# A change to a kernel

A Trainium2 kernel in raw Bass. Each change is traced through the code before it is run; then its result is given, and at the end why.

## The inputs

From the reference program:

~~~python
kernel_name = 'mk_xattn_ffn_d2_seqx_r8_a82b44'
~~~

The reference program's inputs, by name, type and shape:

~~~text
x: float32 [4, 256, 128]
ctx_1024: float32 [4, 512, 128]
mask_BxS2_bf1: bool [4, 512]
mask_1xSxS2_ff0: float32 [1, 256, 512]
L0_xattn_ln_x_g: float32 [128]
L0_xattn_ln_x_b: float32 [128]
L0_xattn_ln_l_g: float32 [128]
L0_xattn_ln_l_b: float32 [128]
L0_xattn_qn_g: float32 [64]
L0_xattn_kn_g: float32 [64]
L0_xattn_Wq: float32 [128, 1024]
L0_xattn_Wkv: float32 [128, 2048]
L0_xattn_Wout: float32 [1024, 128]
L0_xattn_bout: float32 [128]
L0_ffn_group_centroids: float32 [8, 128]
L0_ffn_expert_centroids: float32 [32, 128]
L0_ffn_bias: float32 [32]
L0_ffn_wg: float32 [32, 128, 256]
L0_ffn_wu: float32 [32, 128, 256]
L0_ffn_wd: float32 [32, 256, 128]
L0_ffn_sg: float32 [128, 256]
L0_ffn_su: float32 [128, 256]
L0_ffn_sd: float32 [256, 128]
L1_xattn_kernel_q: float32 [1, 1, 128, 128]
L1_xattn_kernel_k: float32 [1, 1, 128, 128]
L1_xattn_kernel_v: float32 [1, 1, 128, 128]
L1_xattn_bias_q: float32 [128]
L1_xattn_bias_k: float32 [128]
L1_xattn_bias_v: float32 [128]
L1_ffn_Wr: float32 [128, 32]
L1_ffn_br: float32 [32]
L1_ffn_Wg_s: float32 [128, 64]
L1_ffn_bg_s: float32 [64]
L1_ffn_Wu_s: float32 [128, 64]
L1_ffn_bu_s: float32 [64]
L1_ffn_Wd_s: float32 [64, 128]
L1_ffn_bd_s: float32 [128]
L1_ffn_Wg: float32 [32, 128, 64]
L1_ffn_bg: float32 [32, 64]
L1_ffn_Wu: float32 [32, 128, 64]
L1_ffn_bu: float32 [32, 64]
L1_ffn_Wd: float32 [32, 64, 128]
L1_ffn_bd: float32 [32, 128]
~~~

## The kernel

This version passes the check below. Parts that the changes do not touch are left out, as marked.

~~~python
from contextlib import ExitStack
import concourse.bass as bass
from concourse import mybir
def build(nc, A, out):
    f32, bf16, u8, u32 = mybir.dt.float32, mybir.dt.bfloat16, mybir.dt.uint8, mybir.dt.uint32
    ALU = mybir.AluOpType
    ACT = mybir.ActivationFunctionType
    AX = mybir.AxisListType
    P = 128
    NB, S, D = A["x"].shape
    SC = A["ctx_1024"].shape[1]
    XT = NB * S // P
    CT = NB * SC // P
    CTB = SC // P
    QT = S // P
    KT = CTB + QT
    NKEY = KT * P
    DH = A["L0_xattn_qn_g"].shape[0]
    INNER = A["L0_xattn_Wq"].shape[1]
    HP = INNER // P
    NP = NB * HP
    HA = DH + 2
    NE, _, HID = A["L0_ffn_wg"].shape
    NG = A["L0_ffn_group_centroids"].shape[0]
    EG = NE // NG
    K0 = 4
    CAP = int(NB * S / NE * K0 * 1.25)
    HCAP = CAP // 2
    HT = HID // P
    RING = 8
    E2, _, I2 = A["L1_ffn_Wg"].shape
    K1 = 8
    PR = E2 // 2
    NHALF = NB * S // 512
    BIG_NEG = -1.0e30
    ctx = ExitStack()
    with ctx:
        def sb(name, shape, dt=f32):
            return ctx.enter_context(nc.sbuf_tensor(name, shape, dt))
        def sem(name):
            return ctx.enter_context(nc.semaphore(name))
        slots_in = nc.dram_tensor("slots_in", (NE * CAP, D), f32, kind="Internal").ap()
        slots_out = nc.dram_tensor("slots_out", (NE * CAP, D), f32, kind="Internal").ap()
        ident = sb("ident", [P, P])
        ident_b = sb("ident_b", [P, P], bf16)
        earlier = sb("earlier", [P, P], bf16)
# ... lines 47 to 57 left out
        q_scale = sb("q_scale", [HA, 1])
# ... lines 59 to 97 left out
        kT = [sb(f"kT{p}", [HA, 2, NKEY]) for p in range(2)]
        qT = [sb(f"qT{p}", [HA, 2, S]) for p in range(2)]
        kTb = sb("kTb", [HA, 2, NKEY], bf16)
        qTb = sb("qTb", [HA, 2, S], bf16)
# ... lines 102 to 105 left out
        o_tok = [sb(f"o_tok{p}", [P, QT, P]) for p in range(2)]
# ... lines 107 to 162 left out
        PS = ctx.enter_context(nc.psum_tensor("PS", [P, 8, 512], f32))
# ... lines 164 to 179 left out
        ss_done, kn_done, cast_done = (sem(n) for n in "ss_done kn_done cast_done".split())
        w_filled, w_act, w_dve = sem("w_filled"), sem("w_act"), sem("w_dve")
        m_filled, m_read, neg_done = sem("m_filled"), sem("m_read"), sem("neg_done")
        st_done, exp_done, pv_done, o_done, rc_done = (
            sem(n) for n in "st_done exp_done pv_done o_done rc_done".split())
        ln_in, ln_stats, ln_rstd, ln_norm, ln_T, ln_evac = (
            sem(n) for n in "ln_in ln_stats ln_rstd ln_norm ln_T ln_evac".split())
# ... lines 187 to 205 left out
        f_slot = [sem(f"f_slot{r}") for r in range(4)]
        out_ready, out_stored = sem("out_ready"), sem("out_stored")
        SETUP = ([("vec", "dve")] + [("ctx_raw", "act")] * 4 + [("kp", "act")] * 4
                 + [("vp", "dve")] * 4 + [("cent", "dve")]
                 + [("lat", "dve")] * 2 + [("ctx_n", "dve")] * 4 + [("ff0", "act")] * 2)
        def setup_emptied(f):
            who = SETUP[f - 8][1]
            return who, sum(1 for s in SETUP[:f - 7] if s[1] == who)
        def setup_own(kind, k):
            return [i for i, s in enumerate(SETUP) if s[0] == kind][k]
        def work_fills(s):
            v, k = s < NP - 1, s < NP - 2
            return (["V0", "V1"] * v + ["R1"] + ["OT"] * (s > 0) + ["T0", "T1"] * v + ["K0", "K1"] * k
                    + ["T2", "T3", "R0"] * v)
        PRO = ["K0", "K1", "V0", "V1", "T0", "T1", "T2", "T3", "R0", "K2", "K3"]
        E_BANK, M_BANK, W_BANK, O_BANK = 0, 2, 4, 6
        def by_dve(seq):
            return sum(1 for f in seq if f[0] == "T")
        def by_act(seq):
            return len(seq) - by_dve(seq)
        def work(n, s, name):
            seq = work_fills(s)
            k = seq.index(name)
            every, steady = work_fills(0), work_fills(1)
            short = len(steady) - len(work_fills(NP - 2)) if s == NP - 1 else 0
            def base(count, m):
                return (count(PRO) + count(every) - count(steady) + count(steady) * m - short if s > 0
                        else count(PRO))
            before = PRO if s == 0 else work_fills(s - 1)
            at = (before + seq)[:len(before) + k - 1]
            who = "dve" if at[-1][0] == "T" else "act"
            count = by_dve if who == "dve" else by_act
            free = (who, base(count if who == "act" else by_dve, n) - count(before) + count(at))
            if who == "dve" and short:
                free = (who, free[1] + short)
            dves = by_dve(PRO) + by_dve(steady) * n + by_dve(seq[:k + 1])
            return (base(len, n) + k + 1, W_BANK + (base(len, s) + k) % 2, base(by_act, n) + by_act(seq[:k + 1]),
                    dves, free)
        def work_pro(name):
            k = PRO.index(name)
            at = PRO[:k - 1]
            free = None if k < 2 else ("dve", by_dve(at)) if at[-1][0] == "T" else ("act", by_act(at))
            return k + 1, W_BANK + k % 2, by_act(PRO[:k + 1]), by_dve(PRO[:k + 1]), free
        def pairs(eng, pair):
            pair(0, 0)
            pair(1, 1)
            with eng.Fori(1, NP // 2 - 1) as q:
                pair(2 * q, 2)
                pair(2 * q + 1, 3)
            pair(NP - 2, NP - 2)
            pair(NP - 1, NP - 1)
        block = ctx.enter_context(nc.Block())
        @block.sync
        def _(sp):
            sp.dma_start(ctx_tok[:, 0:8, :], A["ctx_1024"].rearrange("b (t p) d -> p (b t) d", p=P)[:, 0:8, :]) \
                .then_inc(ld_ctx, 16)
            sp.dma_start(ctx_tok[:, 8:16, :], A["ctx_1024"].rearrange("b (t p) d -> p (b t) d", p=P)[:, 8:16, :]) \
                .then_inc(ld_ctx, 16)
# ... lines 264 to 289 left out
            def load_weights(e, r):
                sp.dma_start(w_g[r][:, :], A["L0_ffn_wg"][bass.ds(e, 1)].rearrange("a d h -> (a d) h")) \
                    .then_inc(w_slot[r], 16)
                sp.dma_start(w_u[r][:, :], A["L0_ffn_wu"][bass.ds(e, 1)].rearrange("a d h -> (a d) h")) \
                    .then_inc(w_slot[r], 16)
                sp.dma_start(w_d[r][:, :, :],
                             A["L0_ffn_wd"][bass.ds(e, 1)].rearrange("a (c p) d -> p (a c) d", p=P)) \
                    .then_inc(w_slot[r], 16)
            def load_slots(e, r):
                sp.dma_start(xe[r][:, :, :],
                             slots_in[bass.ds(e * CAP, CAP), :].rearrange("(c p) d -> p c d", p=HCAP)) \
                    .then_inc(x_slot[r], 16)
            def store_y(e, k):
                sp.wait_ge(y_evac, e + 1)
                sp.dma_start(slots_out[bass.ds(e * CAP, CAP), :].rearrange("(c p) d -> p c d", p=HCAP),
                             ye[k % 4][:, :, :]).then_inc(y_stored[k % 4], 16)
            for r in range(RING):
                load_weights(r, r)
            def copy_cur(m, p):
                sp.dma_start(act_cur[p][:, :], actT[:, bass.ds(m // HP, 1), :].rearrange("d a k -> d (a k)")) \
                    .then_inc(cur_done[p], 16)
            sp.wait_ge(s0_dve, sum(1 for s in SETUP if s[1] == "dve"))
            copy_cur(0, 0)
            copy_cur(1, 1)
            sp.wait_ge(w_filled, work_pro("V1")[0])
            copy_cur(2, 0)
            def copy_after(n, s):
                sp.wait_ge(w_filled, work(n, s, "V1")[0])
                copy_cur(n + 3, (s + 1) % 2)
            copy_after(0, 0)
# ... lines 320 to 336 left out
            def load_pair(j, r):
                dst = f_w[r]
                sp.dma_start(dst[:, 0, :, :], A["L1_ffn_Wg"][bass.ds(2 * j, 2)].rearrange("e d i -> d e i")) \
                    .then_inc(f_slot[r], 16)
                sp.dma_start(dst[:, 1, :, :], A["L1_ffn_Wu"][bass.ds(2 * j, 2)].rearrange("e d i -> d e i")) \
                    .then_inc(f_slot[r], 16)
                sp.dma_start(f_wd[r], A["L1_ffn_Wd"][bass.ds(2 * j, 2)].rearrange("e i d -> (e i) d")) \
                    .then_inc(f_slot[r], 16)
# ... lines 345 to 357 left out
        def _(pool):
            g = nc.gpsimd
            pool_n = [0]
            def link(ins):
                pool_n[0] += 1
                ins.then_inc(pool_step, 1)
                pool.wait_ge(pool_step, pool_n[0])
# ... lines 365 to 368 left out
            pool.wait_ge(consts_ready, 2)
            g.tensor_copy(ident_b[:, :], ident[:, :]).then_inc(consts_ready, 1)
            g.memset(kn_aug[:, :, :, :], 0.0).then_inc(consts_ready, 1)
            link(g.memset(ones_b[:, :], 1.0))
# ... lines 373 to 398 left out
            link(g.tensor_tensor(cent_n[:, :], cent_n[:, :], neg_half[0:NG + NE, 0:1], ALU.pow))
            g.tensor_scalar(cent[:, :], cent[:, :], cent_n[:, 0:1], None, ALU.mult).then_inc(cent_ready, 1)
            link(g.memset(pair_sel[:, :, :], 0.0))
            for s in range(3):
# ... lines 403 to 406 left out
            pool.wait_ge(consts_ready, 12)
            g.memset(kn_aug[:, 0:KT, :, DH:DH + 1], 1.0).then_inc(consts_ready, 1)
            g.memset(kn_aug[:, KT:KT + QT, :, DH + 1:DH + 2], 1.0).then_inc(consts_ready, 1)
            for p in range(2):
                g.memset(v_aug[p][:, :, :, DH:DH + 1], 1.0).then_inc(consts_ready, 1)
            pool.wait_ge(consts_ready, 16)
            def stand_alone():
                pool.sem_inc(pool_passed, 1)
            def norm_heads(m, t3_count):
                b = m // HP
                for j in range(2):
# ... lines 418 to 425 left out
                    if j == 0 and t3_count is not None:
                        pool.wait_ge(w_filled, t3_count)
                        stand_alone()
                    g.tensor_tensor(
# ... lines 430 to 438 left out
            def norm_of(n, s):
                norm_heads(n + 2, work(n, s, "T3")[0])
# ... lines 441 to 448 left out
            def ln_pow(k):
                pool.wait_ge(ln_stats, XT * (k + 1))
                link(g.tensor_scalar(ve[:, 0:XT], mv[:, 0:XT, 1], 1e-5, None, ALU.add))
                g.tensor_tensor(rstd[:, 0:XT], ve[:, 0:XT], neg_half[:, 0:XT], ALU.pow).then_inc(ln_rstd, 1)
            ln_pow(0)
            pool.wait_ge(ln_norm, XT)
            g.tensor_tensor(hsq[:, :, :], h_tok[:, :, :], h_tok[:, :, :], ALU.mult).then_inc(hsq_done, 1)
            pool.wait_ge(hsq_done, 2)
            link(g.tensor_scalar(rn[:, :], rn[:, :], 1e-24, None, ALU.max))
            g.tensor_tensor(rn[:, :], rn[:, :], neg_half[:, 0:XT], ALU.pow).then_inc(rn_done, 1)
            pool.wait_ge(slots_cleared, 16)
            pool.wait_ge(dest_ready, 2)
            for t in range(XT):
                for k in range(K0):
                    g.indirect_dma_start(
                        out=slots_in[:, :],
                        out_offset=bass.IndirectOffsetOnAxis(ap=dest_in[:, t, k:k + 1], axis=0),
                        in_=h_tok[:, t, :], in_offset=None,
                        bounds_check=NE * CAP - 1, oob_is_err=False).then_inc(scattered, 16)
            for r in range(4):
                pool.wait_ge(y_stored[r], 16 * NE // 4)
            for t in range(XT):
                for k in range(K0):
                    g.indirect_dma_start(
                        out=yg[:, t, k, :], out_offset=None, in_=slots_out[:, :],
                        in_offset=bass.IndirectOffsetOnAxis(ap=dest_out[:, t, k:k + 1], axis=0),
                        bounds_check=NE * CAP - 1, oob_is_err=False).then_inc(gathered[t], 16)
            ln_pow(1)
            for i in range(2 * NB):
                b, c = i // 2, i % 2
                pool.wait_ge(s2_relu, i + 1)
                g.tensor_tensor(lg[b % 2][:, 2 * c:2 * c + 2, :], lg[b % 2][:, 2 * c:2 * c + 2, :],
                                ff0T[:, 2 * c:2 * c + 2, :], ALU.add).then_inc(s2_masked, 1)
            ln_pow(2)
        @block.tensor
        def _(pe):
            t = nc.tensor
            def emptied(free):
                if free is not None:
                    pe.wait_ge(w_act if free[0] == "act" else w_dve, free[1])
            def setup_bank(f):
                if f >= 8:
                    who, n = setup_emptied(f)
                    pe.wait_ge(s0_act if who == "act" else s0_dve, n)
                return f % 8
            pe.wait_ge(consts_ready, 2)
            for f, (kind, _) in enumerate(SETUP):
                k = f - setup_own(kind, 0)
                bank = setup_bank(f)
                if kind == "vec":
                    pe.wait_ge(ld_rows, 16 * n_row_dmas)
                    pe.wait_ge(mask_cast, 1)
                    t.transpose(PS[:, bank, 0:48], vec_rows[:, :], ident[0:48, 0:48])
                    last = t.transpose(PS[:, bank, 64:64 + CT], mask_f[:, :], ident[0:CT, 0:CT])
                elif kind == "ctx_raw":
                    pe.wait_ge(ld_ctx, 32)
                    for i in range(4):
                        last = t.transpose(PS[:, bank, i * P:(i + 1) * P], ctx_tok[:, 4 * k + i, :], ident[:, :])
                elif kind == "kp":
                    pe.wait_ge(ld_k1, 48)
                    pe.wait_ge(s0_act, k + 1)
                    last = t.matmul(PS[:, bank, :], w_kqv1[:, 1, :], ctxT[:, 512 * k:512 * (k + 1)],
                                    start=True, stop=True)
                elif kind == "vp":
                    pe.wait_ge(s0_act, 4)
                    for i in range(4):
                        last = t.matmul(PS[:, bank, i * P:(i + 1) * P], ctxT[:, (4 * k + i) * P:(4 * k + i + 1) * P],
                                        w_kqv1[:, 2, :], start=True, stop=True)
                elif kind == "cent":
                    pe.wait_ge(cent_ready, 1)
                    last = t.transpose(PS[:, bank, 0:NG + NE], cent[:, :], ident[0:NG + NE, 0:NG + NE])
                elif kind == "lat":
                    pe.wait_ge(norm_x, 4 * k + 4)
                    for i in range(4):
                        last = t.transpose(PS[:, bank, i * P:(i + 1) * P], h_tok[:, 4 * k + i, :], ident[:, :])
                elif kind == "ctx_n":
                    pe.wait_ge(norm_ctx, 4 * k + 4)
                    for i in range(4):
                        last = t.transpose(PS[:, bank, i * P:(i + 1) * P], ctx_n[:, 4 * k + i, :], ident[:, :])
                elif kind == "ff0":
                    pe.wait_ge(ld_ff0, 16)
                    for i in range(CTB):
                        last = t.transpose(PS[:, bank, i * P:(i + 1) * P], ff0[:, k, i * P:(i + 1) * P], ident[:, :])
                last.then_inc(s0_filled, 1)
            pe.wait_ge(s0_act, sum(1 for s in SETUP if s[1] == "act"))
            pe.wait_ge(s0_dve, sum(1 for s in SETUP if s[1] == "dve"))
            def project(m, s, name, info):
                _, bank, _, _, free = info
                emptied(free)
                half = int(name[1]) % 2
                if name[0] == "K" and half == 0:
                    pe.wait_ge(cur_done[s % 2], (m - s % 2) * 8 + 16)
                cols = bass.ds(m % HP * P, P)
                for i in range(2 if name == "V1" else 4):
                    tile_i = 4 * half + i
                    a = 1 if name[0] == "V" else 2 if tile_i >= KT else 0
                    if tile_i >= KT:
                        tile_i -= QT
                    last = t.matmul(PS[:, bank, i * P:(i + 1) * P], act_cur[s % 2][:, tile_i * P:(tile_i + 1) * P],
                                    w_qkv[:, a, cols], start=True, stop=True)
                last.then_inc(w_filled, 1)
            def turn(m, name, info):
                _, bank, _, _, free = info
                emptied(free)
                j = int(name[1])
                if j < 2:
                    pe.wait_ge(kn_done, 3 * m + 2 + j)
                for i in range(4):
                    last = t.transpose(PS[0:HA, bank, i * P:(i + 1) * P],
                                       kn_aug[:, 4 * (j % 2) + i, j // 2, :], ident[:, :])
                last.then_inc(w_filled, 1)
            def maxima(n, h, js):
                for j in js:
                    qt, c = j // 2, j % 2
                    pe.wait_ge(cast_done, 2 * n + h + 1)
                    if not (isinstance(n, int) and 8 * n + 4 * h + j < 2):
                        pe.wait_ge(m_read, 8 * n + 4 * h + j - 1)
                    t.matmul(PS[:, M_BANK + j % 2, 0:NKEY // 2], qTb[:, h, qt * P:(qt + 1) * P],
                             kTb[:, h, c * (NKEY // 2):(c + 1) * (NKEY // 2)], start=True, stop=True) \
                        .then_inc(m_filled, 1)
            def shift_row(n, h, info):
                _, bank, _, _, free = info
                emptied(free)
                pe.wait_ge(neg_done, 2 * n + h + 1)
                for qt in range(QT):
                    last = t.matmul(PS[DH:DH + 1, bank, qt * P:(qt + 1) * P], negm[:, qt:qt + 1], ident_b[:, :],
                                    start=True, stop=True)
                last.then_inc(w_filled, 1)
            def by_act_before(n, s):
                return work(n, s, "R1")[2] - (3 if s < NP - 1 else 1)
            def scores(n, s, c, row_count):
                h, kc = c // 3, c % 3
                if kc == 0:
                    pe.wait_ge(w_act, row_count)
                if not (s == 0 and c < 2):
                    pe.wait_ge(exp_done, 6 * n + c - 1)
                for kt in range(2):
                    last = t.matmul(PS[:, E_BANK + c % 2, kt * S:(kt + 1) * S],
                                    kT[s % 2][:, h, (2 * kc + kt) * P:(2 * kc + kt + 1) * P],
                                    qT[s % 2][:, h, :], start=True, stop=True)
                last.then_inc(st_done, 1)
            def weigh(n, s, c):
                h, kc = c // 3, c % 3
                pe.wait_ge(exp_done, 6 * n + c + 1)
                if kc == 0 and s > 0:
                    pe.wait_ge(o_done, 2 * n + h - 1)
                for kt in range(2):
                    for qt in range(QT):
                        last = t.matmul(PS[:, O_BANK + h, qt * (DH + 1):(qt + 1) * (DH + 1)],
                                        pT[c % 2][:, kt, qt * P:(qt + 1) * P], v_aug[s % 2][:, 2 * kc + kt, h, :],
                                        start=(kc == 0 and kt == 0 and qt == 0), stop=(kc == 2 and kt == 1),
                                        skip_group_check=True)
                last.then_inc(pv_done, 1)
            def turn_out(n, s, info):
                _, bank, _, _, free = info
                emptied(free)
                pe.wait_ge(o_done, 2 * n + 2)
                for qt in range(QT):
                    last = t.transpose(PS[:, bank, qt * P:(qt + 1) * P], o_tok[s % 2][:, qt, :], ident[:, :])
                last.then_inc(w_filled, 1)
            pe.wait_ge(ld_qkv, 32)
            for name in ("K0", "K1", "V0", "V1"):
                project(0, 0, name, work_pro(name))
            for name in ("T0", "T1", "T2", "T3"):
                turn(0, name, work_pro(name))
            maxima(0, 0, range(4))
            shift_row(0, 0, work_pro("R0"))
            for name in ("K2", "K3"):
                project(1, 1, name, work_pro(name))
            def pair(n, s):
                def w(name):
                    return work(n, s, name)
                last, kq = s > NP - 2, s < NP - 2
                if s > 0:
                    weigh(n - 1, s - 1, 5)
                scores(n, s, 0, work_pro("R0")[2] if s == 0 else by_act_before(n, s))
                maxima(n, 1, (0, 1))
                if not last:
                    project(n + 1, s + 1, "V0", w("V0"))
                scores(n, s, 1, None)
                weigh(n, s, 0)
                maxima(n, 1, (2, 3))
                if not last:
                    project(n + 1, s + 1, "V1", w("V1"))
                scores(n, s, 2, None)
                weigh(n, s, 1)
                shift_row(n, 1, w("R1"))
                if s > 0:
                    turn_out(n - 1, s - 1, w("OT"))
                if not last:
                    turn(n + 1, "T0", w("T0"))
                    turn(n + 1, "T1", w("T1"))
                if kq:
                    project(n + 2, s + 2, "K0", w("K0"))
                scores(n, s, 3, w("R1")[2])
                weigh(n, s, 2)
                if kq:
                    project(n + 2, s + 2, "K1", w("K1"))
                if not last:
                    turn(n + 1, "T2", w("T2"))
                    turn(n + 1, "T3", w("T3"))
                    maxima(n + 1, 0, (0, 1))
                scores(n, s, 4, None)
                weigh(n, s, 3)
                if not last:
                    maxima(n + 1, 0, (2, 3))
                scores(n, s, 5, None)
                weigh(n, s, 4)
                if not last:
                    shift_row(n + 1, 0, w("R0"))
            pairs(pe, pair)
            weigh(NP - 1, NP - 1, 5)
            END = work(NP - 1, NP - 1, "OT")
            pe.wait_ge(w_act, END[2])
            pe.wait_ge(o_done, 2 * NP)
            for qt in range(QT):
                last = t.transpose(PS[:, W_BANK, qt * P:(qt + 1) * P], o_tok[(NP - 1) % 2][:, qt, :], ident[:, :])
            last.then_inc(w_filled, 1)
            pe.wait_ge(ld_w0, 64)
            pe.wait_ge(w_act, END[2] + 1)
            pe.wait_ge(exp_done, 6 * NP)
            pe.wait_ge(m_read, 8 * NP)
            for i in range(XT):
                b, qt = i // QT, i % QT
                for c in range(HP):
                    last = t.matmul(PS[:, i, 0:D], oT[:, b * HP + c, qt * P:(qt + 1) * P], w_out[:, c, :],
                                    start=(c == 0), stop=(c == HP - 1))
                last.then_inc(op_filled, 1)
            def turn_h(k):
                for i in range(XT):
                    if i % 4 == 0:
                        pe.wait_ge(ln_norm, XT * k + i + 4)
                    last = t.transpose(PS[:, i // 4, (i % 4) * P:(i % 4 + 1) * P], h_tok[:, i, :], ident[:, :])
                    if i % 4 == 3:
                        last.then_inc(ln_T, 1)
# ... lines 684 to 689 left out
            def shared_up(v):
                j, half = v // 2, v % 2
                if v >= 2:
                    pe.wait_ge(sh_mul, v - 1)
                for a in range(2):
                    last = t.matmul(PS[:, 2 + 2 * a + v % 2, :], w_sh0[:, a, j * P:(j + 1) * P],
                                    hT[:, half * 512:(half + 1) * 512], start=True, stop=True)
                last.then_inc(sh_filled, 1)
# ... lines 698 to 700 left out
            for i in range(XT):
                for j in range(i + 1):
                    last = t.matmul(PS[:, 7, i * NE:(i + 1) * NE], earlier[:, :] if j == i else ones_b[:, :],
                                    sel_b[:, j, :], start=(j == 0), stop=(j == i))
            last.then_inc(pos_ready, 1)
# ... lines 706 to 763 left out
            def scores1(i):
                b, c = i // 2, i % 2
                if i >= 2:
                    pe.wait_ge(s2_relu, i - 1)
                for kt in range(2):
                    col = b * SC + (2 * c + kt) * P
                    last = t.matmul(PS[:, 4 + i % 2, kt * S:(kt + 1) * S], kpT[:, col:col + P],
                                    qpT[:, b * S:(b + 1) * S], start=True, stop=True)
                last.then_inc(s2_filled, 1)
            def weigh1(b):
                pe.wait_ge(s2_masked, 2 * b + 2)
                if b >= 2:
                    pe.wait_ge(o2_read, b - 1)
                for qt in range(QT):
                    for kt in range(CTB):
                        last = t.matmul(PS[:, 6 + b % 2, qt * D:(qt + 1) * D], lg[b % 2][:, kt, qt * P:(qt + 1) * P],
                                        vp[:, b * CTB + kt, :], start=(kt == 0), stop=(kt == CTB - 1))
                last.then_inc(o2_filled, 1)
# ... lines 782 to 793 left out
            last.then_inc(r1_filled, 1)
            def up1(v, v0, w_gate, w_up, rows, spread=None):
                half = v0 % 2
                if not (isinstance(v, int) and v < 2):
                    pe.wait_ge(f_h, v - 1)
                cols = hT[:, half * 512:(half + 1) * 512]
                t.matmul(PS[0:rows, 0 + half, :], w_gate, cols, start=True, stop=True)
                last = t.matmul(PS[0:rows, 2 + half, :], w_up, cols, start=True, stop=True)
                if spread is not None:
                    last = t.matmul(PS[:, 4 + half, :], spread, splitT[:, half * 512:(half + 1) * 512],
                                    start=True, stop=True)
                last.then_inc(f_filled, 1)
            def down1(v, half, w, rows, first=False):
                pe.wait_ge(f_h, v + 1)
                for q in range(4):
                    last = t.matmul(PS[:, 6 + half, q * D:(q + 1) * D], f_hT[half][0:rows, q * P:(q + 1) * P], w,
                                    start=(first and q == 0), stop=True, skip_group_check=True)
                last.then_inc(f_acc, 1)
# ... lines 812 to 831 left out
            def unit(j, r, half, down):
                v = 2 * j + 2 + half
                if half == 0:
                    pe.wait_ge(f_slot[r], (j - r) * 12 + 48)
                up1(v, half, f_w[r][:, 0, :, :].rearrange("d e i -> d (e i)"),
                    f_w[r][:, 1, :, :].rearrange("d e i -> d (e i)"), P,
                    spread=pair_sel[:, bass.ds(j, 1), :].rearrange("p a c -> p (a c)"))
                if down:
                    rd = r if half else (r - 1) % 4
                    down1(v - 1, 1 - half, f_wd[rd], P)
# ... lines 842 to 853 left out
        def _(act):
# ... lines 855 to 861 left out
            def row(i, name, lo, n):
                act.dma_start(vec_rows[i:i + 1, lo:lo + n], A[name].rearrange("(a n) -> a n", a=1)) \
                    .then_inc(ld_rows, 16)
# ... lines 865 to 873 left out
            for dst, name, n in ((bias0_b, "L0_ffn_bias", NE), (bv_b, "L1_xattn_bias_v", D),
                                 (bout_b, "L0_xattn_bout", D), (br_b, "L1_ffn_br", E2)):
                act.dma_start(dst[:, :], A[name].partition_broadcast(P)).then_inc(ld_bc, 16)
            for f, (kind, who) in enumerate(SETUP):
                if who != "act":
                    continue
                k = f - setup_own(kind, 0)
                src = PS[:, f % 8, :]
                act.wait_ge(s0_filled, f + 1)
                if kind == "ctx_raw":
                    s_.activation(ctxT[:, 512 * k:512 * (k + 1)], src, ACT.Copy).then_inc(s0_act, 1)
                elif kind == "kp":
                    act.wait_ge(vec_ready, 1)
                    s_.activation(kpT[:, 512 * k:512 * (k + 1)], src, ACT.Relu, bias=vec[:, 5:6]) \
                        .then_inc(s0_act, 1)
                elif kind == "ff0":
                    s_.activation(ff0T[:, :, k * P:(k + 1) * P], src.rearrange("p (c q) -> p c q", c=CTB), ACT.Copy) \
                        .then_inc(s0_act, 1)
            def keep_v(s, name, info):
                count, bank, _, _, _ = info
                act.wait_ge(w_filled, count)
                lo, hi = (0, 4) if name == "V0" else (4, KT)
                s_.activation(v_aug[s % 2][:, lo:hi, :, 0:DH],
                              PS[:, bank, 0:(hi - lo) * P].rearrange("p (t h d) -> p t h d", t=hi - lo, h=2),
                              ACT.Copy).then_inc(w_act, 1)
            def keep_kq(m, s, j, info):
                count, bank, _, _, _ = info
                act.wait_ge(w_filled, count)
                if j == 0 and s > 0:
                    act.wait_ge(kn_done, 3 * m)
                src = PS[:, bank, :].rearrange("p (t n) -> p t n", t=4)
                s_.activation(kq_sq[:, 4 * j:4 * j + 4, :], src, ACT.Square)
                s_.activation(kq_raw[:, 4 * j:4 * j + 4, :], src, ACT.Copy).then_inc(w_act, 1)
            def cast(s, h, w_dve_count):
                act.wait_ge(w_dve, w_dve_count)
                s_.activation(kTb[:, h, :], kT[s % 2][:, h, :], ACT.Copy)
                s_.activation(qTb[:, h, :], qT[s % 2][:, h, :], ACT.Copy).then_inc(cast_done, 1)
            def keep_row(s, h, info):
                count, bank, _, _, _ = info
                act.wait_ge(w_filled, count)
                s_.activation(qT[s % 2][DH:DH + 1, h, :], PS[DH:DH + 1, bank, 0:S], ACT.Copy).then_inc(w_act, 1)
            def keep_out(n, count, bank):
                act.wait_ge(w_filled, count)
                act.sem_inc(act_passed, 1)
                s_.activation(oT[:, bass.ds(n, 1), :].rearrange("p a s -> p (a s)"), PS[:, bank, 0:S], ACT.Copy) \
                    .then_inc(w_act, 1)
            def exps(n, s, c):
                act.wait_ge(st_done, 6 * n + c + 1)
                if not (s == 0 and c < 2):
                    act.wait_ge(pv_done, 6 * n + c - 1)
                s_.activation(pT[c % 2][:, :, :], PS[:, E_BANK + c % 2, :].rearrange("p (k q) -> p k q", k=2),
                              ACT.Exp).then_inc(exp_done, 1)
            for j in range(2):
                keep_kq(0, 0, j, work_pro(f"K{j}"))
            for name in ("V0", "V1"):
                keep_v(0, name, work_pro(name))
            for h in range(2):
                cast(0, h, work_pro(f"T{2 * h + 1}")[3])
            keep_row(0, 0, work_pro("R0"))
            for j in range(2):
                keep_kq(1, 1, j, work_pro(f"K{2 + j}"))
            def pair(n, s):
                def w(name):
                    return work(n, s, name)
                last, kq = s > NP - 2, s < NP - 2
                exps(n, s, 0)
                if not last:
                    keep_v(s + 1, "V0", w("V0"))
                exps(n, s, 1)
                if not last:
                    keep_v(s + 1, "V1", w("V1"))
                exps(n, s, 2)
                keep_row(s, 1, w("R1"))
                if s > 0:
                    keep_out(n - 1, w("OT")[0], w("OT")[1])
                if kq:
                    keep_kq(n + 2, s + 2, 0, w("K0"))
                exps(n, s, 3)
                if not last:
                    cast(s + 1, 0, w("T1")[3])
                if kq:
                    keep_kq(n + 2, s + 2, 1, w("K1"))
                exps(n, s, 4)
                if not last:
                    cast(s + 1, 1, w("T3")[3])
                exps(n, s, 5)
                if not last:
                    keep_row(s + 1, 0, w("R0"))
            pairs(act, pair)
            keep_out(NP - 1, work(NP - 1, NP - 1, "OT")[0] + 1, W_BANK)
            def keep_hT(k):
                for i in range(2):
                    act.wait_ge(ln_T, 2 * k + i + 1)
                    s_.activation(hT[:, 512 * i:512 * (i + 1)], PS[:, i, :], ACT.Copy).then_inc(ln_evac, 1)
            keep_hT(0)
            def shared_silu(v):
                act.wait_ge(sh_filled, v + 1)
                if v >= 2:
                    act.wait_ge(sh_mul, v - 1)
                s_.activation(sg_t[v % 2][:, :], PS[:, 2 + v % 2, :], ACT.Silu).then_inc(sh_silu, 1)
            shared_silu(0)
            shared_silu(1)
            act.wait_ge(top_ready, 1)
            s_.activation(gate[:, :, :], gate[:, :, :], ACT.Exp).then_inc(gexp_done, 1)
            shared_silu(2)
            shared_silu(3)
            def expert(e, k, up, turn_in=True):
                if turn_in:
                    act.wait_ge(t_filled, e + 1)
                    if not (isinstance(e, int) and e < 2):
                        act.wait_ge(gu_filled, e - 1)
                    s_.activation(xeT[k % 2][:, :], PS[:, k % 2, 0:CAP], ACT.Copy).then_inc(xeT_done, 1)
                if up:
                    r = (k - 1) % RING
                    act.wait_ge(gu_filled, e)
                    if not (isinstance(e, int) and e < 3):
                        act.wait_ge(he_done, e - 2)
                    s_.activation(sge[r % 2][:, :, :], PS[:, 2 + r % 2, 0:HT * CAP].rearrange("p (j c) -> p j c", j=HT),
                                  ACT.Silu).then_inc(silu_done, 1)
            for e in range(RING):
# ... lines 994 to 1004 left out
            for i in range(2 * NB):
# ... lines 1006 to 1009 left out
                s_.activation(lg[b % 2][:, 2 * c:2 * c + 2, :], PS[:, 4 + i % 2, :].rearrange("p (k q) -> p k q", k=2),
                              ACT.Relu, scale=float(D) ** -0.5).then_inc(s2_relu, 1)
            keep_hT(2)
            act.wait_ge(logits_ready, 1)
            s_.activation(aff2[:, :, :], aff[:, :, :], ACT.Exp, scale=-1.0).then_inc(e1_exp, 1)
            def silu1(v, half, rows, bias):
                act.wait_ge(f_filled, v + 1)
                if not (isinstance(v, int) and v < 2):
                    act.wait_ge(f_h, v - 1)
                act.sem_inc(act_passed, 1)
                s_.activation(f_sg[half][0:rows, :], PS[0:rows, half, :], ACT.Silu, bias=bias).then_inc(f_silu, 1)
            for half in range(2):
                silu1(half, half, I2, vec[0:I2, 8:9])
            for i in range(2):
                act.wait_ge(wT_filled, i + 1)
                s_.activation(wT[:, 512 * i:512 * (i + 1)], PS[0:E2 + 1, 4 + i, :], ACT.Copy).then_inc(wT_ready, 1)
            act.wait_ge(wT_filled, 3)
            s_.activation(splitT[:, :], PS[:, 7, :].bitcast(bf16)[0:96, 0:XT * P], ACT.Copy).then_inc(wT_ready, 1)
            with act.Fori(0, PR) as j:
                for half in range(2):
                    silu1(2 * j + 2 + half, half, P, vec[:, bass.ds(10 + j, 1)])
        @block.vector
        def _(dve):
            v_ = nc.vector
            dve_n = [0]
            def link(ins):
                dve_n[0] += 1
                ins.then_inc(dve_step, 1)
                dve.wait_ge(dve_step, dve_n[0])
            def normalize(dst, src, t):
                return v_.tensor_scalar(dst, src, mv[:, t, 0:1], rstd[:, t:t + 1], ALU.subtract, ALU.mult)
            v_.memset(vec_rows[:, :], 0.0).then_inc(rows_clear, 1)
# ... lines 1042 to 1073 left out
            for f, (kind, who) in enumerate(SETUP):
# ... lines 1075 to 1079 left out
                if kind == "vec":
                    v_.tensor_copy(vec[:, :], src[:, 0:48]).then_inc(vec_ready, 1)
                    v_.tensor_scalar(mask_bias[:, :], src[:, 64:64 + CT], -BIG_NEG, BIG_NEG, ALU.mult, ALU.add) \
                        .then_inc(mask_ready, 1)
# ... lines 1084 to 1086 left out
                elif kind == "vp":
                    dve.wait_ge(ld_bc, 64)
                    dst = vp[:, 4 * k:4 * k + 4, :]
                    v_.tensor_tensor(dst, src.rearrange("p (t d) -> p t d", t=4),
                                     bv_b[:, :].unsqueeze(1).broadcast_to([P, 4, D]), ALU.add).then_inc(s0_dve, 1)
                elif kind == "cent":
                    v_.tensor_copy(centT[:, :], src[:, 0:NG + NE]).then_inc(s0_dve, 1)
                elif kind == "lat":
                    v_.tensor_scalar(actT[:, 2 * k:2 * k + 2, SC:NKEY], src.rearrange("p (b s) -> p b s", b=2),
                                     vec[:, 2:3], vec[:, 3:4], ALU.mult, ALU.add).then_inc(s0_dve, 1)
                elif kind == "ctx_n":
                    v_.tensor_scalar(actT[:, k, 0:SC], src, vec[:, 0:1], vec[:, 1:2], ALU.mult, ALU.add) \
                        .then_inc(s0_dve, 1)
            dve.wait_ge(s0_dve, sum(1 for f in SETUP if f[1] == "dve"))
            v_.tensor_scalar(vp[:, :, :], vp[:, :, :], 0.0, None, ALU.max).then_inc(vp_ready, 1)
            def sum_squares(j, w_act_count):
                dve.wait_ge(w_act, w_act_count)
                v_.tensor_reduce(ss[:, 8 * j:8 * j + 8],
                                 kq_sq[:, 4 * j:4 * j + 4, :].rearrange("p t (h d) -> p (t h) d", h=2), AX.X, ALU.add) \
                    .then_inc(ss_done, 1)
            def keep_turned(s, name, info):
                count, bank, _, _, _ = info
                dve.wait_ge(w_filled, count)
                h = int(name[1]) // 2
                if int(name[1]) % 2 == 0:
                    v_.tensor_copy(kT[s % 2][:, h, 0:4 * P], PS[0:HA, bank, :]).then_inc(w_dve, 1)
                else:
                    v_.tensor_copy(kT[s % 2][:, h, 4 * P:6 * P], PS[0:HA, bank, 0:2 * P])
                    v_.tensor_scalar(qT[s % 2][:, h, :], PS[0:HA, bank, 2 * P:4 * P], q_scale[:, 0:1], None,
                                     ALU.mult).then_inc(w_dve, 1)
            def row_maxima(n, h):
                for j in range(4):
                    dve.wait_ge(m_filled, 8 * n + 4 * h + j + 1)
                    v_.tensor_reduce(mx4[:, j // 2, j % 2:j % 2 + 1], PS[:, M_BANK + j % 2, 0:NKEY // 2], AX.X,
                                     ALU.max).then_inc(m_read, 1)
                dve.wait_ge(m_read, 8 * n + 4 * h + 4)
                v_.tensor_reduce(negm[:, :], mx4[:, :, :], AX.X, ALU.max, negate=True).then_inc(neg_done, 1)
            def divide(n, s, h):
                src = PS[:, O_BANK + h, 0:QT * (DH + 1)].rearrange("p (q d) -> p q d", q=QT)
                dve.wait_ge(pv_done, 6 * n + 3 * h + 3)
                v_.reciprocal(rc[h][:, :], src[:, :, DH]).then_inc(rc_done, 1)
                dve.wait_ge(rc_done, 2 * n + h + 1)
                v_.tensor_tensor(o_tok[s % 2][:, :, h * DH:(h + 1) * DH], src[:, :, 0:DH],
                                 rc[h][:, :].unsqueeze(2).broadcast_to([P, QT, DH]), ALU.mult).then_inc(o_done, 1)
            for j in range(2):
                sum_squares(j, work_pro(f"K{j}")[2])
            for name in ("T0", "T1", "T2", "T3"):
                keep_turned(0, name, work_pro(name))
            row_maxima(0, 0)
            for j in range(2):
                sum_squares(j, work_pro(f"K{2 + j}")[2])
            def pair(n, s):
                last, kq = s > NP - 2, s < NP - 2
                if s > 0:
                    divide(n - 1, s - 1, 1)
                row_maxima(n, 1)
                if not last:
                    for name in ("T0", "T1"):
                        keep_turned(s + 1, name, work(n, s, name))
                if kq:
                    sum_squares(0, work(n, s, "K0")[2])
                divide(n, s, 0)
                if not last:
                    for name in ("T2", "T3"):
                        keep_turned(s + 1, name, work(n, s, name))
                    row_maxima(n + 1, 0)
                if kq:
                    sum_squares(1, work(n, s, "K1")[2])
            pairs(dve, pair)
            divide(NP - 1, NP - 1, 1)
            dve.wait_ge(xb_ready, 1)
            for i in range(XT):
                dve.wait_ge(op_filled, i + 1)
                last = v_.tensor_tensor(x_tok[:, i, :], x_tok[:, i, :], PS[:, i, 0:D], ALU.add)
            link(last)
            def layernorm(k):
                for i in range(XT):
                    last = v_.bn_stats(st[:, i, :], x_tok[:, i, :])
                link(last)
                for i in range(XT):
                    v_.bn_aggr(mv[:, i, :], st[:, i, :]).then_inc(ln_stats, 1)
                dve.wait_ge(ln_rstd, k + 1)
                for i in range(XT):
                    normalize(h_tok[:, i, :], x_tok[:, i, :], i).then_inc(ln_norm, 1)
# ... lines 1171 to 1226 left out
            link(v_.scalar_tensor_tensor(posk[:, :, :], keep[:, :, :], -1e6, slot_f[:, :, :], ALU.mult, ALU.add))
            v_.tensor_scalar(dest_in[:, :, :], posk[:, :, :], 1e6, None, ALU.add).then_inc(dest_ready, 1)
            link(v_.tensor_tensor(gate[:, :, :], gate[:, :, :], keep[:, :, :], ALU.mult))
            for v in range(4):
# ... lines 1231 to 1321 left out
            for i in range(XT):
                dve.wait_ge(f_acc, 2 * PR + 2 if i >= 4 else 2 * PR + 1)
                v_.tensor_tensor(h_tok[:, i, :], x_tok[:, i, :], PS[:, 6 + i // 4, (i % 4) * D:(i % 4 + 1) * D],
                                 ALU.add).then_inc(out_ready, 1)
def kernel(**inputs):
# ... lines 1327 to 1331 left out
    for name, value in inputs.items():
        a = np.ascontiguousarray(value)
        arrays[f"in_{name}"] = a
        aps[name] = nc.dram_tensor(f"in_{name}", a.shape, mybir.dt.from_np(a.dtype), kind="ExternalInput").ap()
    out = nc.dram_tensor("out_x", arrays["in_x"].shape, mybir.dt.float32, kind="ExternalOutput").ap()
# ... lines 1337 to 1340 left out
~~~

## The check

Each version is built for the chip and then run in the instruction-level simulator with its race detector on. The run must end, and the outputs must be finite and agree with the reference within bounds. A version can fail by a data race, a semaphore race, a deadlock, NaN or inf, wrong values, a read of memory that it has not written, or a refusal by the build. The simulator fills memory that was never written with NaN and refuses most reads of bytes that still belong to an earlier tile.

## Change 1, to the kernel above

~~~diff
--- before.py
+++ after.py
@@ -218,11 +218,16 @@
             return (["V0", "V1"] * v + ["R1"] + ["OT"] * (s > 0) + ["T0", "T1"] * v + ["K0", "K1"] * k
                     + ["T2", "T3", "R0"] * v)
         PRO = ["K0", "K1", "V0", "V1", "T0", "T1", "T2", "T3", "R0", "K2", "K3"]
-        E_BANK, M_BANK, W_BANK, O_BANK = 0, 2, 4, 6
+        E_BANK, M_BANK, O_BANK = 0, 2, 7
+        W_BANK = {name: 4 + k % 3 for k, name in enumerate(work_fills(1))} | {"K2": 4, "K3": 5}
         def by_dve(seq):
             return sum(1 for f in seq if f[0] == "T")
         def by_act(seq):
             return len(seq) - by_dve(seq)
+        def until_left(seq, name):
+            while seq and W_BANK[seq[-1]] != W_BANK[name]:
+                seq = seq[:-1]
+            return seq
         def work(n, s, name):
             seq = work_fills(s)
             k = seq.index(name)
@@ -232,20 +237,19 @@
                 return (count(PRO) + count(every) - count(steady) + count(steady) * m - short if s > 0
                         else count(PRO))
             before = PRO if s == 0 else work_fills(s - 1)
-            at = (before + seq)[:len(before) + k - 1]
+            at = until_left((before + seq)[:len(before) + k], name)
             who = "dve" if at[-1][0] == "T" else "act"
             count = by_dve if who == "dve" else by_act
-            free = (who, base(count if who == "act" else by_dve, n) - count(before) + count(at))
+            free = (who, base(count, n) - count(before) + count(at))
             if who == "dve" and short:
                 free = (who, free[1] + short)
             dves = by_dve(PRO) + by_dve(steady) * n + by_dve(seq[:k + 1])
-            return (base(len, n) + k + 1, W_BANK + (base(len, s) + k) % 2, base(by_act, n) + by_act(seq[:k + 1]),
-                    dves, free)
+            return base(len, n) + k + 1, W_BANK[name], base(by_act, n) + by_act(seq[:k + 1]), dves, free
         def work_pro(name):
             k = PRO.index(name)
-            at = PRO[:k - 1]
-            free = None if k < 2 else ("dve", by_dve(at)) if at[-1][0] == "T" else ("act", by_act(at))
-            return k + 1, W_BANK + k % 2, by_act(PRO[:k + 1]), by_dve(PRO[:k + 1]), free
+            at = until_left(PRO[:k], name)
+            free = None if not at else ("dve", by_dve(at)) if at[-1][0] == "T" else ("act", by_act(at))
+            return k + 1, W_BANK[name], by_act(PRO[:k + 1]), by_dve(PRO[:k + 1]), free
         def pairs(eng, pair):
             pair(0, 0)
             pair(1, 1)
@@ -486,6 +490,8 @@
             def emptied(free):
                 if free is not None:
                     pe.wait_ge(w_act if free[0] == "act" else w_dve, free[1])
+                    if free[0] == "dve":
+                        pe.wait_ge(cast_done, free[1])
             def setup_bank(f):
                 if f >= 8:
                     who, n = setup_emptied(f)
@@ -560,7 +566,7 @@
             def maxima(n, h, js):
                 for j in js:
                     qt, c = j // 2, j % 2
-                    pe.wait_ge(cast_done, 2 * n + h + 1)
+                    pe.wait_ge(cast_done, 4 * n + 2 * h + 2)
                     if not (isinstance(n, int) and 8 * n + 4 * h + j < 2):
                         pe.wait_ge(m_read, 8 * n + 4 * h + j - 1)
                     t.matmul(PS[:, M_BANK + j % 2, 0:NKEY // 2], qTb[:, h, qt * P:(qt + 1) * P],
@@ -594,7 +600,7 @@
                     pe.wait_ge(o_done, 2 * n + h - 1)
                 for kt in range(2):
                     for qt in range(QT):
-                        last = t.matmul(PS[:, O_BANK + h, qt * (DH + 1):(qt + 1) * (DH + 1)],
+                        last = t.matmul(PS[:, O_BANK, (QT * h + qt) * (DH + 1):(QT * h + qt + 1) * (DH + 1)],
                                         pT[c % 2][:, kt, qt * P:(qt + 1) * P], v_aug[s % 2][:, 2 * kc + kt, h, :],
                                         start=(kc == 0 and kt == 0 and qt == 0), stop=(kc == 2 and kt == 1),
                                         skip_group_check=True)
@@ -662,7 +668,7 @@
             pe.wait_ge(w_act, END[2])
             pe.wait_ge(o_done, 2 * NP)
             for qt in range(QT):
-                last = t.transpose(PS[:, W_BANK, qt * P:(qt + 1) * P], o_tok[(NP - 1) % 2][:, qt, :], ident[:, :])
+                last = t.transpose(PS[:, W_BANK["OT"], qt * P:(qt + 1) * P], o_tok[(NP - 1) % 2][:, qt, :], ident[:, :])
             last.then_inc(w_filled, 1)
             pe.wait_ge(ld_w0, 64)
             pe.wait_ge(w_act, END[2] + 1)
@@ -904,10 +910,16 @@
                 src = PS[:, bank, :].rearrange("p (t n) -> p t n", t=4)
                 s_.activation(kq_sq[:, 4 * j:4 * j + 4, :], src, ACT.Square)
                 s_.activation(kq_raw[:, 4 * j:4 * j + 4, :], src, ACT.Copy).then_inc(w_act, 1)
-            def cast(s, h, w_dve_count):
-                act.wait_ge(w_dve, w_dve_count)
-                s_.activation(kTb[:, h, :], kT[s % 2][:, h, :], ACT.Copy)
-                s_.activation(qTb[:, h, :], qT[s % 2][:, h, :], ACT.Copy).then_inc(cast_done, 1)
+            def cast(s, name, info):
+                count, bank, _, _, _ = info
+                act.wait_ge(w_filled, count)
+                h = int(name[1]) // 2
+                if int(name[1]) % 2 == 0:
+                    s_.activation(kTb[:, h, 0:4 * P], PS[0:HA, bank, :], ACT.Copy).then_inc(cast_done, 1)
+                else:
+                    s_.activation(kTb[:, h, 4 * P:6 * P], PS[0:HA, bank, 0:2 * P], ACT.Copy)
+                    s_.activation(qTb[:, h, :], PS[0:HA, bank, 2 * P:4 * P], ACT.Copy, scale=q_scale[:, 0:1]) \
+                        .then_inc(cast_done, 1)
             def keep_row(s, h, info):
                 count, bank, _, _, _ = info
                 act.wait_ge(w_filled, count)
@@ -927,8 +939,8 @@
                 keep_kq(0, 0, j, work_pro(f"K{j}"))
             for name in ("V0", "V1"):
                 keep_v(0, name, work_pro(name))
-            for h in range(2):
-                cast(0, h, work_pro(f"T{2 * h + 1}")[3])
+            for name in ("T0", "T1", "T2", "T3"):
+                cast(0, name, work_pro(name))
             keep_row(0, 0, work_pro("R0"))
             for j in range(2):
                 keep_kq(1, 1, j, work_pro(f"K{2 + j}"))
@@ -946,21 +958,23 @@
                 keep_row(s, 1, w("R1"))
                 if s > 0:
                     keep_out(n - 1, w("OT")[0], w("OT")[1])
+                if not last:
+                    cast(s + 1, "T0", w("T0"))
+                    cast(s + 1, "T1", w("T1"))
                 if kq:
                     keep_kq(n + 2, s + 2, 0, w("K0"))
                 exps(n, s, 3)
-                if not last:
-                    cast(s + 1, 0, w("T1")[3])
                 if kq:
                     keep_kq(n + 2, s + 2, 1, w("K1"))
+                if not last:
+                    cast(s + 1, "T2", w("T2"))
+                    cast(s + 1, "T3", w("T3"))
                 exps(n, s, 4)
-                if not last:
-                    cast(s + 1, 1, w("T3")[3])
                 exps(n, s, 5)
                 if not last:
                     keep_row(s + 1, 0, w("R0"))
             pairs(act, pair)
-            keep_out(NP - 1, work(NP - 1, NP - 1, "OT")[0] + 1, W_BANK)
+            keep_out(NP - 1, work(NP - 1, NP - 1, "OT")[0] + 1, W_BANK["OT"])
             def keep_hT(k):
                 for i in range(2):
                     act.wait_ge(ln_T, 2 * k + i + 1)
@@ -1122,7 +1136,7 @@
                 dve.wait_ge(m_read, 8 * n + 4 * h + 4)
                 v_.tensor_reduce(negm[:, :], mx4[:, :, :], AX.X, ALU.max, negate=True).then_inc(neg_done, 1)
             def divide(n, s, h):
-                src = PS[:, O_BANK + h, 0:QT * (DH + 1)].rearrange("p (q d) -> p q d", q=QT)
+                src = PS[:, O_BANK, QT * h * (DH + 1):QT * (h + 1) * (DH + 1)].rearrange("p (q d) -> p q d", q=QT)
                 dve.wait_ge(pv_done, 6 * n + 3 * h + 3)
                 v_.reciprocal(rc[h][:, :], src[:, :, DH]).then_inc(rc_done, 1)
                 dve.wait_ge(rc_done, 2 * n + h + 1)
~~~

### Trace

**Step 1. Hunks in order.**
- Bank table: `O_BANK` goes from 6 to 7. `W_BANK` becomes a dict: V0 4, V1 5, R1 6, OT 4, T0 5, T1 6, K0 4, K1 5, T2 6, T3 4, R0 5, K2 4, K3 5.
- `until_left`, `work`, `work_pro`: the fill that must be emptied is the last earlier one in the same bank.
- `emptied`: a "dve" predecessor also waits on `cast_done`.
- `maxima`: waits `cast_done` 4n+2h+2.
- `weigh`: both heads in bank 7, columns `(QT*h+qt)*(DH+1)`.
- Final transpose and last `keep_out`: bank `W_BANK["OT"]`.
- `cast`: ACT reads the T fill from PSUM, waits `w_filled` instead of `w_dve`, and increments `cast_done` once per T fill.
- ACT order: T0, T1 casts before K0; T2, T3 casts after K1.
- `divide`: reads bank 7 at the head's columns.

**Step 2. Bank rotation, prologue.** Does each fill wait for its bank? K0 and K1 have no predecessor. V0 (4) waits K0, act 1. V1 (5) waits K1, act 2. T0 (5) waits V1, act 4. T1 (6) has none. T2 (6) waits T1, dve 2 and cast 2. T3 (4) waits V0, act 3. R0 (5) waits T0, dve 1. K2 (4) waits T3, dve 4. K3 (5) waits R0, act 5. The counts match `by_act` and `by_dve` of the prefix.

**Step 3. Rotation, pairs.** Pair 0: R1 (6) follows prologue T2. The result is 4 − 4 + 3 = 3, which is right. T0 follows V1, T1 follows R1, and K0 follows V0 because OT is absent. Pair 2: `base(by_dve, 2)` = 4+4−4+8 = 12 and 12 T fills precede it. V0 follows T3: 12−4+4 = 12. Pair NP-2 lacks K0 and K1: T3 follows OT, R0 follows T0. Last pair: `short` = 2 is subtracted and added back for dve. R1 waits T2 at 4n+3 and OT waits T3 at 4n+4, both right. The final transpose waits `END[2]`, the evacuation of OT in bank 4. No fill overwrites an unread one.

**Step 4. Cast counts.** Four increments per pair, in T0..T3 order, the same numbering as `w_dve`. `maxima(n,0)` needs T0 and T1: 4n+2. `maxima(n,1)` needs all four: 4n+4. Overwriting `kTb[:,0]` waits for the T0 fill. PE issues that after `maxima(n,0)`, and matmuls complete in program order. The h=1 half is covered by T2 in the same way.

**Step 5. The removed `w_dve` wait.** It ordered DVE's `kT`/`qT` writes before `scores` and before ACT's write of row DH. Is another chain left? In DVE, `keep_turned` T0..T3 precede `row_maxima(n+1,0)`, whose last operation increments `neg_done`. `shift_row` waits `neg_done`, then increments `w_filled`, and `keep_row` waits for that. DVE is strict FIFO. `scores` then waits on the `w_act` count of the row. PE also waits `w_dve` directly: T2's fill waits for T1, and the next V0 for T3. The R1 path has `neg_done` 2n+2. The chain holds.

**Step 6. Deadlock?** PE in a middle pair: K0 waits OT (ACT `keep_out`, before the casts); K1 waits T0 by DVE and ACT; T2 waits T1; T3 waits K0; R0 waits K1. ACT order is R1, OT, T0, T1, K0, exps 3, K1, T2, T3. `exps(3)` needs `scores(3)`, which PE issues after K0 and before K1. `exps(4)` needs `scores(4)`, after T3. DVE takes T0 and T1 after `row_maxima(n,1)`, whose fills come earlier. No cycle appears.

**Step 7. Operands of the cast.** ACT reads 66 partitions of fp32 PSUM and writes bf16 SBUF, with a [66,1] scale. ScalarE may read PSUM, and pointer scale is supported. The writer of `q_scale` is in omitted lines, so its order before ACT is not settled on the page.

**Step 8. Written bits in bank 7.** `start=True` for head 1 at c=3 clears the bank's bits while head 0's sum lies there. Head 0's group ended at c=2, and only bits are cleared, not data. The later qt finds clear bits and overwrites. Head 0 of the next pair starts after c=5 in PE order. The two groups are never open together, so the values survive. Columns reach 2·QT·65 = 260 with QT=2, below 512.

**Step 9. Who orders DVE and PE in bank 7?** Head 0 is read by `divide(n,s,0)`, after `pv_done` 6n+3. PE next writes the bank in `weigh(n,s,3)`. Its waits are `exp_done` 6n+4 and, for s>0, `o_done, 2n + h - 1` = 2n with h=1. `o_done` = 2n means only that `divide(n-1,·,1)` ended; `divide(n,0)` raises it to 2n+1. For n=0 there is no `o_done` wait at all.

Does another wait close it? Between `weigh 2` and `weigh 3` PE waits for: K1 on T0; T2 on T1's `w_dve` and `cast_done`; T3 on K0 by ACT; `maxima(n+1,0,(0,1))` on `cast_done` 4n+6, ACT's T0 and T1 casts, and on `m_read` 8n+7 and 8n+8, that is `row_maxima(n,1)`; `scores(4)` on `exp_done` 6n+3. In DVE all those events (T0, T1, `row_maxima(n,1)`) come before `divide(n,s,0)`. The first PE wait on a later DVE event is `maxima(n+1,0,(2,3))` at `m_read` 8n+9, after `weigh 3`. ACT's casts of T2 and T3 wait only `w_filled`; the old cast's `w_dve` wait on T3, which lay after the divide, is gone and came after exps 4 in any case. The printed waits leave nothing ordering the two.

**Step 10. The other direction.** `weigh(n,s,0)` waits `o_done` 2n−1, which is `divide(n-1,0)`. `divide(n-1,s-1,1)` may still be reading bank 7. The intervening `maxima(n,1,(0,1))` waits `m_read` 8n+3 and 8n+4, both before that divide in DVE. V0 waits T3, also before. This is open too. The waits suited one bank per head and were left unchanged. The bytes are disjoint, yet the Trainium skill's PSUM page says a TensorE write and a VectorE read of one bank × quadrant collide whatever the address, and that PSUM must be guarded by bank.

**Step 11. T banks.** After one `w_filled`, ACT's `cast` and DVE's `keep_turned` both read, say, bank 5 for T0, on the same partitions, with no order between them. The same page counts ScalarE-read with VectorE-read in one bank as a collision. Refill is safe, since PE waits for both; the reads themselves are not separated.

**Step 12. Epilogue.** Output projection writes banks 0..7 after `o_done` 2NP, `exp_done`, `m_read` and the last `w_act`. Bank 7 is free by then, so this place closes.

**Step 13. Weighing.** Counts, values and progress hold. Two PSUM bank conflicts stand open: ACT against DVE on every T fill, met first in the prologue, and PE against DVE in bank 7 from pair 0 onward. The forecast is a data race by bank conflict. The remaining doubt is whether the detector judges by bank or by overlapping bytes; judged by bytes, the version would pass.

Verdict before the run: it fails with a data race (chance of passing: 30 in 100).

### Result

The version failed with a data race.

~~~text
PsumBankConflict: PSUM bank conflict (core 0): Activation READ(PS) and the earlier DVE READ(PS) both use PSUM bank 5, partitions 0-31, and nothing orders them: the earlier instruction is DVE instruction #118 and engine Activation is only synchronized with DVE instructions through #116.
Prior Instruction I-3710 : DVE TensorCopy wait:S[w_filled]>=5 out=[dt.float32@kT0_set:[[1536, 66], [1, 512]]] in=[dt.float32@PS_set+2560:[[4096, 66], [1, 512]]]  update:S[w_dve]++1
Current Instruction I-2969 : ACT Activation wait:S[w_filled]>=5 out=[dt.bfloat16@kTb_set:[[1536, 66], [1, 512]]] in=[dt.float32@PS_set+2560:[[4096, 66], [1, 512]], 0, 1, 0] func=ActivationFunctionType.Copy  update:S[cast_done]++1
~~~

## Trying a fix

Step 11 found this: the prologue's T0 fill, `w_filled` 5, in bank 5, is read by DVE #118 (`kT0`) and by ACT (`kTb`), synchronized through #116 only. `cast` needs a `w_dve` wait. Steps 9 and 10's bank 7 gaps need later `o_done` counts in `weigh`.

~~~diff
--- before.py
+++ after.py
@@ -597,6 +597,6 @@
                 h, kc = c // 3, c % 3
                 pe.wait_ge(exp_done, 6 * n + c + 1)
-                if kc == 0 and s > 0:
-                    pe.wait_ge(o_done, 2 * n + h - 1)
+                if kc == 0 and s + h > 0:
+                    pe.wait_ge(o_done, 2 * n + h)
                 for kt in range(2):
                     for qt in range(QT):
@@ -912,6 +912,7 @@
                 s_.activation(kq_raw[:, 4 * j:4 * j + 4, :], src, ACT.Copy).then_inc(w_act, 1)
             def cast(s, name, info):
-                count, bank, _, _, _ = info
+                count, bank, _, dves, _ = info
                 act.wait_ge(w_filled, count)
+                act.wait_ge(w_dve, dves)
                 h = int(name[1]) // 2
                 if int(name[1]) % 2 == 0:
~~~

Each cast now follows DVE's reads of its T fill, and each head's first `weigh` follows the preceding divide, so both shared-bank conflicts close. The new waits could deadlock, but `divide(n,s,0)` needs only `weigh(n,s,2)` and earlier work, and `divide(n-1,s-1,1)` only `weigh(n-1,s-1,5)`; DVE's T2 and T3 need neither exps 4 nor `weigh(n,s,3)`. Left-out Pool waits and a hidden second fault remain as risks; passing is likely. Chance of passing: 88 in 100.

The patched version passed the check.

The run confirms that the check passes with all three waits in place; it tests no hunk alone, and the patched version was not run on a chip. The patch cures the fault and keeps the PSUM casts and the single O bank. It gives up the overlap of ACT's and DVE's reads of one T fill. The forecast's "only `weigh(n-1,s-1,5)`" leaves out `row_maxima(n,0)` and, where it runs, `sum_squares(1, ...)`, ahead of that divide in DVE's queue; PE and ACT issue the work they wait for in pair n−1, so no cycle comes of it.

## Why change 1 failed

The rule, in the Trainium skill's PSUM page, is that two engines may not use one bank × quadrant at once, reads against reads and disjoint columns included. Before the change DVE alone read a T fill, ACT cast from SBUF after `w_dve`, and `O_BANK + h` gave each head its own bank.

A chip would be harmed whenever the accesses overlap: the page reports `PSUM_COLLISION`, status 1004 and mostly wrong data for ScalarE-read with VectorE-read. The failing version was not run on one.

The trace in hindsight. The forecast before the first run was right, by the real cause. Step 11 decided it, and step 13 placed it first, in the prologue. The result answers step 13's doubt for two reads: the check refuses them by bank. Both took the same bytes, so disjoint columns were not tested.

The second fault (steps 9 and 10), PE against DVE in bank 7, recounts correctly: `o_done` 2n at c=3 covers only up to `divide(n-1,·,1)`, and 2n−1 at c=0 only up to `divide(n-1,·,0)`. No run named it, so that the check would have refused it is only likely. The patched version waits one count more in both places.

Step 7 left the write of `q_scale` open. In the patched version ACT's first use of it, in the T1 cast, follows DVE's own use in `keep_turned`, so a write ordered before DVE's use is ordered before ACT's too. The write itself stays in omitted lines.

To carry over. When a second engine is made to read a PSUM tile directly, or two tiles are merged into one bank, look for a wait that orders each pair of engines in that bank × quadrant, even for two reads or disjoint columns. A shared "filled" semaphore does not order its readers.
